# A change to a kernel

A Trainium2 kernel in raw Bass. Each change is traced through the code before it is run; then its result is given, and at the end why.

## The inputs

From the reference program:

~~~python
kernel_name = 'mk_early_fusion_d1_tok_img1024_r4_0dfabd'
~~~

The reference program's inputs, by name, type and shape:

~~~text
x: float32 [16, 3, 128, 128]
txt: float32 [16, 77, 256]
L0_tok_ln1_g: float32 [768]
L0_tok_ln1_b: float32 [768]
L0_tok_W: float32 [256, 768]
L0_tok_b: float32 [256]
L0_tok_ln2_g: float32 [256]
L0_tok_ln2_b: float32 [256]
L0_attn_wq: float32 [256, 256]
L0_attn_bq: float32 [256]
L0_attn_wk: float32 [256, 256]
L0_attn_bk: float32 [256]
L0_attn_wv: float32 [256, 256]
L0_attn_bv: float32 [256]
L0_attn_wp: float32 [256, 256]
L0_attn_bp: float32 [256]
L0_ffn_W1: float32 [8, 256, 512]
L0_ffn_b1: float32 [8, 512]
L0_ffn_W3: float32 [8, 256, 512]
L0_ffn_b3: float32 [8, 512]
L0_ffn_W2: float32 [8, 512, 256]
L0_ffn_b2: float32 [8, 256]
L0_ffn_Wg: float32 [256, 8]
L0_ffn_bg: float32 [8]
L0_ffn_Wf: float32 [256, 256]
L0_ffn_bf: float32 [256]
~~~

## The kernel

This version passes the check below. Parts that the changes do not touch are left out, as marked.

~~~python
import concourse.bass as bass
from concourse import mybir
from contextlib import ExitStack
from collections import namedtuple
import math
Step = namedtuple("Step", "j half quarter z x")
def early_fusion_block(nc, A, out):
    fp32 = mybir.dt.float32
    bf16 = mybir.dt.bfloat16
    fp16 = mybir.dt.float16
    ALU = mybir.AluOpType
    ACT = mybir.ActivationFunctionType
    AX = mybir.AxisListType
    P = 128
    B = 16
    C, PS = 3, 16
    G = 8
    IMG = G * G
    TXT = 77
    T = IMG + TXT
    TL = T - P
    N = B * T
    D = 256
    KD = D // P
    H, HD = 16, 16
    E, HID = 8, 512
    MH = HID // P
    NI = G
    NT = NI + (TXT + 7) // 8
    LAST = TXT - 8 * (NT - NI - 1)
    NP = NT * P
    EPS = 1e-5
    BIG = -1e30
    SCALE = HD ** -0.5
    FC = C * PS * PS // P
    QG = [(0, 0, 8), (0, 8, 8), (1, 0, 6), (1, 6, 5), (1, 11, 5), (2, 0, 16)]
    PART = [(0, IMG), (IMG, T - LAST), (T - LAST, T)]
    SROWS = 3 * HD
    TS = 160
    NS = 3
    WM = KD * HID
    WE = 2 * KD * HID + MH * D
    NST = (2 * N + E * (P - 1)) // P
    GG = [(0, 6), (6, 6), (12, 6)]
    GR = [(0, 12), (12, 6)]
    QR = H // KD * TL
    ORDER = list(range(NI, NT)) + list(range(NI))
    def tile_rows(i):
        return P if i < NT - 1 else B * LAST
    def flat_cols(v, g):
        part, b0, n = g
        return v.rearrange("p (b t) -> p b t", t=T)[:, b0:b0 + n, PART[part][0]:PART[part][1]]
    def tile_cols(v, g):
        part, b0, n = g
        if part == 0:
            return v[:, 0:NI * P].rearrange("p (w b hh) -> p b hh w", w=NI, b=B)[:, b0:b0 + n]
        if part == 1:
            return v[:, NI * P:(NT - 1) * P].rearrange("p (j b t) -> p b j t", b=B, t=8)[:, b0:b0 + n]
        o = (NT - 1) * P
        return v[:, o + LAST * b0:o + LAST * (b0 + n)].rearrange("p (b t) -> p b t", t=LAST)
    def tile_order(v, b, part):
        if part == 0:
            return v[:, :, 0:NI * P].rearrange("p k (w c) -> p k w c", c=P)[:, :, :, 8 * b:8 * b + 8].rearrange(
                "p k w hh -> p k hh w")
        if part == 1:
            return v[:, :, NI * P:(NT - 1) * P].rearrange("p k (j c) -> p k j c", c=P)[:, :, :, 8 * b:8 * b + 8]
        o = (NT - 1) * P + LAST * b
        return v[:, :, o:o + LAST]
    def dram_tile(v, i):
        if i < NI:
            return v[:, i:IMG:G, :]
        a = IMG + 8 * (i - NI)
        return v[:, a:min(a + 8, T), :]
    qk_dram = nc.dram_tensor("qk_scratch", (2, 2, D, N), fp16, kind="Internal").ap()
    x2_dram = nc.dram_tensor("x2_scratch", (NP, 2 * D), fp16, kind="Internal").ap()
    y_dram = nc.dram_tensor("y_scratch", (2 * NP + NST * P, D), fp32, kind="Internal").ap()
    v_dram = nc.dram_tensor("v_scratch", (B, T, 2 * H * (HD + 1)), fp16, kind="Internal").ap()
    ctx = ExitStack()
    with ctx:
        def sb(name, shape, dt=fp32):
            return ctx.enter_context(nc.sbuf_tensor(name, shape, dt))
        def sem(name):
            return ctx.enter_context(nc.semaphore(name))
# ... lines 84 to 92 left out
        before = sb("before", [P, P], bf16)
        jmask = sb("jmask", [P, 4])
        qsel = sb("qsel", [P, TL], fp16)
        bmask = sb("bmask", [P, H // KD])
        qtmp = sb("qtmp", [P, H // KD, TL])
        qsel2 = sb("qsel2", [P, TL])
        sel = sb("sel", [P, E, P], fp16)
        brow = sb("brow", [P, 2 * HID + D], fp16)
# ... lines 101 to 114 left out
        img = shared_a.rearrange("p (c y x) -> p c y x", c=C, y=PS)
        qk = shared_b.bitcast(fp16).rearrange("p (w s n) -> p w s n", w=4, s=2)
        xnT = shared_c[:, :].bitcast(fp16).rearrange("p (s k n) -> p s k n", s=2, k=KD)
        WU = WM // 2
        stage = sb("stage", [P, 2, WU])
        spare = weights[:, 21312:24576]
        SQ, SK = NS * H * TS // 2, NS * H * (T + 3) // 2
# ... lines 122 to 129 left out
        NB = 6
# ... lines 131 to 134 left out
        def ln1(f, w):
            k = NB + 4 * (f % C) + 2 * w + f // C
            return cols[:, k:k + 1]
# ... lines 138 to 140 left out
        BP, BF = range(2)
# ... lines 142 to 151 left out
        xn = sb("xn", [P, 2, D])
        vt = spare[:, 10 * D:10 * D + 2 * H * (HD + 1)].bitcast(fp16).rearrange("p (b s h d) -> p b s h d", b=2, s=2, h=H)
        Qs = arena[:, 0:SQ].bitcast(fp16).rearrange("p (z h t) -> p z h t", z=NS, h=H)
        Ks = arena[:, SQ:SQ + SK].bitcast(fp16).rearrange("p (z h t) -> p z h t", z=NS, h=H)
        def stack(t, b, heads, cols, first=0, end=P):
            return t[first:end, b % NS, heads, cols]
        pw = arena[:, SQ + SK:SQ + SK + H * P].bitcast(fp16).rearrange("p (s h q) -> p s h q", s=2, h=H)
        HQ = H // 4
# ... lines 160 to 162 left out
        VW = 2 * H * (HD + 1)
        Vm_flat = sb("Vm", [P, NS * VW], fp16)
        Vm = Vm_flat[:, :].rearrange("p (z s h d) -> p z s h d", z=NS, s=2, h=H)
        Vl = sb("Vl", [TL, NS, 2, H, HD + 1], fp16)
        mx = sb("mx", [P, 2, H])
        mxl = sb("mxl", [P, 4])
        mall = sb("mall", [P, 2, 2, H], fp16)
        mT = sb("mT", [2 * H, 2, T], fp16)
        pl_words = sb("pl", [P, 2 * H * TL])
        plw = sb("plw", [P, 2, 2, H, TL], fp16)
        shift = sb("shift", [P, 1])
        rd = sb("rd", [P, H])
# ... lines 175 to 188 left out
        def part_of(n, dt=fp32):
            a = at_word[0]
            at_word[0] += n
            return shared_c[:, a:a + n] if dt == fp32 else shared_c[:, a:a + n].bitcast(dt)
        NX = 4
# ... lines 194 to 197 left out
        sh = part_of(HID, fp16).rearrange("p (z n) -> p z n", z=2)
        sl = part_of(HID, fp16).rearrange("p (z n) -> p z n", z=2)
        yt = part_of(2 * D).rearrange("p (z d) -> p z d", z=2)
        gy = [t[:, 0:NT * D].rearrange("p (t d) -> p t d", t=NT) for t in (shared_c, arena)]
        fT = arena[:, X0:X0 + 2 * D].rearrange("p (z k n) -> p z k n", z=2, k=KD)
        NM = 4
        mt = arena[:, X0 + 2 * D:X0 + (2 + NM) * D].rearrange("p (z d) -> p z d", z=NM)
        ot = arena[:, X0 + (2 + NM) * D:X0 + (4 + NM) * D].rearrange("p (z d) -> p z d", z=2)
        i32 = mybir.dt.int32
        E0, EW = X0 + 9 * D, NT * E
        def per_expert(k, dt=fp32):
            t = arena[:, E0 + k * EW:E0 + (k + 1) * EW]
            return (t if dt == fp32 else t.bitcast(dt)[:, 0:EW]).rearrange("p (t e) -> p t e", e=E)
        lg, rk = per_expert(0), per_expert(1)
        chosen = per_expert(2, bf16)
        slots = per_expert(4)
        gs = sb("gs", [P, NT])
        CW = GR[0][1] * E * E
        cmp1, cmp2 = (Vm_flat[:, CW * k:CW * (k + 1)].bitcast(bf16).rearrange("p (t a b) -> p t a b", b=E, a=E) for k in range(2))
        pick = arena[:, E0 + 5 * EW:E0 + 7 * EW].rearrange("p (k t e) -> p k t e", k=2, t=NT)
        slot_f = sb("slot_f", [P, 2, NT])
        slot_i = sb("slot_i", [P, 2, NT], i32)
        tile_f = sb("tile_f", [P, 2, NT])
        tile_h = sb("tile_h", [P, 2, NT], fp16)
        place = sb("place", [P, 2, NT], fp16)
        jh = sb("jh", [P, NST], fp16)
        gate = sb("gate", [P, 2, NT])
        more = per_expert(3, bf16).rearrange("p t e -> p (t e)").rearrange("p (e t) -> p e t", e=E)
        tiles_of = sb("tiles_of", [P, E])
        before_e = pick[:, 0, 0:E, :]
        zero_dram = nc.dram_tensor("zero_scratch", (2, H, T), fp16, kind="Internal").ap()
        tbase = sb("tbase", [P, E])
        tend = sb("tend", [P, E])
        jge = attended[:, 0:NST * E].rearrange("p (j e) -> p j e", e=E)
        jcol = pl_words[:, 0:8 * NST].rearrange("p (r j) -> p r j", j=NST)
        src_i = sb("src_i", [P, NST], i32)
        dst_i = sb("dst_i", [P, NST], i32)
        tab = sb("tab", [1, NST], i32)
        ps = ctx.enter_context(nc.psum_tensor("ps", [P, 8 * 512], fp32))
        def bank(k, n=512):
            return ps[:, 512 * k:512 * k + n]
        s_ws = sem("wtok_in"); s_img = sem("image_in"); s_par = sem("params_in"); s_col = sem("columns_in"); s_row = sem("rows_in"); s_wt2 = sem("weights_in")
        s_txt = sem("text_in"); s_wf = sem("wf_in"); s_zero = sem("zeros_out"); s_vout = [sem("v_out0"), sem("v_out1")]; s_qkout = sem("qk_out")
        s_stack = [sem(f"stack_in{z}") for z in range(NS)]; s_v = [sem(f"values_in{z}") for z in range(NS)]; s_mrow = [sem("mrow_in0"), sem("mrow_in1")]
        s_we = [sem("expert_w_in0"), sem("expert_w_in1")]; s_out = [sem("out_done0"), sem("out_done1")]
        s_x2 = sem("x2_out"); s_xg = [sem(f"xg_in{z}") for z in range(NX)]; s_y = [sem("y_out0"), sem("y_out1")]
        s_gy = [sem(f"outputs_in{g}") for g in range(3)]
        c_const = sem("consts_ready"); c_id = sem("ident_ready"); c_i0 = sem("consts_step"); c_hb = sem("h_plus_bp"); c_hf = sem("h_plus_bf")
        c_w = sem("w_split"); c_x2l = sem("x2_lo"); c_br = sem("brow_step")
        d_ = sem("vector_steps"); d_h0 = sem("h_tail_zeroed")
        d_ve = sem("var_ready"); d_wg = sem("wT_scaled"); d_crow = sem("crow_ready")
        d_tok = sem("patch_normed"); d_emb = sem("embed_taken"); d_xn = sem("xn_ready"); d_xT = sem("xnT_lo"); d_w16 = sem("wqkv_lo"); d_v = sem("v_ready")
        d_lo = sem("qk_lo"); d_pl = sem("exp_lo"); d_bp = sem("bp_ready"); d_g = sem("image_scaled"); d_mx = sem("max_taken"); d_ml = sem("last_max_taken"); d_mc = sem("max_rows_split")
        d_mT = sem("mT_ready"); d_at = sem("attn_normed"); d_pr = sem("residual_measured"); d_r = sem("residual_added"); d_x2 = sem("xn2_ready")
        d_lg = sem("logits_shifted"); d_ch = sem("choice_ready");         d_tab = sem("table_ready"); d_oh = sem("pairs_marked"); d_xi = sem("rows_known")
        d_u = sem("u_ready"); d_sl = sem("s_lo"); d_sT = sem("sT_copied"); d_y = sem("y_ready")
        d_mt = sem("mixed_ready"); d_o = sem("o_ready")
        a_wt = sem("wT_copied"); a_sd = sem("std_ready"); a_tT = sem("patchT_copied"); a_xT = sem("xnT_copied")
        a_hi = sem("qk_hi"); a_vh = sem("v_hi"); a_w16 = sem("wqkv_hi"); a_ph = sem("exp_hi"); a_ex = sem("exp_done"); a_aT = sem("attnT_copied"); a_wh = sem("w_hi")
        a_x2 = sem("x2f_copied"); a_x2h = sem("x2_hi"); a_ge = sem("gate_exp"); a_xh = sem("x_hi"); a_t3 = sem("h3_copied")
        a_s = sem("silu_done"); a_sh = sem("s_hi"); a_b = sem("biases_copied"); a_m = sem("first_weighed"); a_fT = sem("mixT_copied")
        p_wt = sem("wT_done"); p_cr = sem("crow_done"); p_tT = sem("patchT_done"); p_emb = sem("embed_done")
        p_xT = sem("xnT_done"); p_v = sem("v_done"); p_qk = sem("qk_done"); p_S = sem("S_done"); p_St = sem("St_done")
        p_mT = sem("mT_done"); p_pv = sem("pv_done"); p_aT = sem("attnT_done"); p_pj = sem("proj_done")
        p_x2 = sem("x2T_done"); p_lg = sem("logits_done"); p_inv = sem("slots_inverted"); p_cnt = sem("counts_done")
        p_X = sem("xT_done"); p_H3 = sem("h3_done"); p_H1 = sem("h1_done"); p_T = sem("sT_done"); p_O = sem("y_done")
        p_b = sem("biasT_done"); p_bv = sem("bvWp_done"); p_fT = sem("mixT_done"); p_f = sem("final_done")
        NPAR = 9
        def at_least(eng, s, n):
            if not (isinstance(n, int) and n <= 0):
                eng.wait_ge(s, n)
        def step(j):
            return Step(j, j // 2, j // 4, j % 2, j % 4)
        def shifted_step(t, n):
            return Step(t.j + n, t.half + (t.z + n) // 2, t.quarter + (t.x + n) // 4, (t.z + n) % 2, (t.x + n) % 4)
        def over_tiles(eng, body):
            for j in range(3):
                body(step(j))
            with eng.Fori(0, (NST - 7) // 4) as i:
                for c in range(4):
                    body(Step(i * 4 + (3 + c), i * 2 + (3 + c) // 2, i + (3 + c) // 4, (3 + c) % 2, (3 + c) % 4))
            for j in range(NST - 4, NST):
                body(step(j))
        def is_step(t, *js):
            return isinstance(t.j, int) and t.j in js
        block = ctx.enter_context(nc.Block())
        def qk_bank(u):
            part, _, n = QG[u % len(QG)]
            m = PART[part][1] - PART[part][0]
            return bank(u % 4, n * m).rearrange("p (b t) -> p b t", b=n)
        @block.sync
        def _(sp):
            sp.dma_start(wtok[:, :, :], A["L0_tok_W"].rearrange("(m p) f -> p m f", p=P)).then_inc(s_ws, 16)
            for c in range(C):
                sp.dma_start(shared_a[:, 2048 * c:2048 * (c + 1)],
                             A["x"][:, c, :, :].rearrange("b (hh y) x -> b hh (y x)", y=PS)).then_inc(s_img, 16)
            sp.wait_ge(d_h0, 1)
            for j in range(NT - NI):
                i = NI + j
                sp.dma_start(h[0:tile_rows(i), i, :], A["txt"][:, 8 * j:min(8 * j + 8, TXT), :]).then_inc(s_txt, 16)
            for w, name in enumerate(("wq", "wk", "wv", "wp")):
                sp.dma_start(wqkv[:, w, :, :] if w < 3 else wp[:, :, :], A["L0_attn_" + name].rearrange("(k p) n -> p k n", p=P)).then_inc(s_wt2, 16)
            sp.dma_start(wg[:, :, :], A["L0_ffn_Wg"].rearrange("(k p) n -> p k n", p=P)).then_inc(s_wt2, 16)
            for n, i in enumerate(ORDER):
                sp.wait_ge(d_v, n + 1)
                sp.dma_start(dram_tile(v_dram, i), vt[0:tile_rows(i), n % 2, :, :, :].rearrange("p s h d -> p (s h d)")
                             ).then_inc(s_vout[n % 2], 16)
            sp.wait_ge(c_br, 4)
            sp.dma_start(zero_dram[:, :, :], Qs[SROWS:SROWS + 2, 0, :, 0:T]).then_inc(s_zero, 16)
            for w in range(4):
                sp.wait_ge(d_lo, len(QG) * (w + 1))
                for k in range(2):
                    sp.dma_start(qk_dram[w // 2, k, P * (w % 2):P * (w % 2) + P, :], qk[:, w, k, :]).then_inc(s_qkout, 16)
            sp.wait_ge(s_vout[0], 16 * (NT // 2))
            sp.wait_ge(s_vout[1], 16 * (NT // 2))
            sp.wait_ge(s_qkout, 16 * 8)
            sp.wait_ge(s_zero, 16)
            def load_stack(b):
                z = b % NS
                if b >= NS:
                    sp.wait_ge(p_St, 3 * (b - NS) + 3)
                    sp.dma_start(stack(Qs, b, slice(0, H), slice(0, T), SROWS, SROWS + 2), zero_dram[:, :, :]).then_inc(s_stack[z], 16)
                t0 = b * T
                for w, dst, parts in ((0, Qs, (0, 1, 0)), (1, Ks, (0, 0, 1))):
                    for r, s in enumerate(parts):
                        sp.dma_start(stack(dst, b, slice(0, H), slice(0, T), HD * r, HD * (r + 1)),
                                     qk_dram[w, s, :, t0:t0 + T].rearrange("(h d) t -> d h t", d=HD)
                                     ).then_inc(s_stack[z], 16)
                if b >= NS:
                    sp.wait_ge(p_pv, b - NS + 1)
                sp.dma_start(Vm[:, z, :, :, :].rearrange("p s h d -> p (s h d)"), v_dram[b, 0:P, :]).then_inc(s_v[z], 16)
                sp.dma_start(Vl[:, z, :, :, :].rearrange("p s h d -> p (s h d)"), v_dram[b, P:T, :]).then_inc(s_v[z], 16)
            def load_mrow(b):
                sp.wait_ge(d_mT, b + 1)
                sp.wait_ge(p_S, 3 * b + 3)
                sp.dma_start(stack(Qs, b, slice(0, H), slice(0, T), SROWS, SROWS + 2), mT[:, b % 2, :]).then_inc(s_mrow[b % 2], 16)
            load_stack(0)
            load_stack(1)
            load_mrow(0)
            load_stack(2)
            for b in range(B):
                if b + 1 < B:
                    load_mrow(b + 1)
                if b + NS < B:
                    load_stack(b + NS)
            sp.wait_ge(d_pl, 5 * B)
            sp.dma_start(wf[:, :, :], A["L0_ffn_Wf"].rearrange("(k p) n -> p k n", p=P)).then_inc(s_wf, 16)
            for g, (t0, n) in enumerate(GG):
                sp.wait_ge(c_x2l, g + 1)
                sp.dma_start(x2_dram[P * t0:P * (t0 + n), :].rearrange("(t p) n -> p t n", p=P),
                             x2hl[:, t0:t0 + n, :, :].rearrange("p t s d -> p t (s d)")).then_inc(s_x2, 16)
            sp.wait_ge(d_y, NST)
            sp.wait_ge(s_y[0], 16 * ((NST + 1) // 2))
            sp.wait_ge(s_y[1], 16 * (NST // 2))
            for g, (t0, n) in enumerate(GG):
                full = n if t0 + n < NT else n - 1
                for k in range(2):
                    o = NP * k + P * t0
                    sp.dma_start(gy[k][:, t0:t0 + full, :], y_dram[o:o + P * full, :].rearrange("(t p) d -> p t d", p=P)
                                 ).then_inc(s_gy[g], 16)
                    if full < n:
                        o += P * full
                        sp.dma_start(gy[k][0:tile_rows(NT - 1), NT - 1, :], y_dram[o:o + tile_rows(NT - 1), :]).then_inc(s_gy[g], 16)
            for i in range(NT):
                sp.wait_ge(d_o, i + 1)
                sp.dma_start(dram_tile(out, i), ot[0:tile_rows(i), i % 2, :]).then_inc(s_out[i % 2], 16)
            sp.wait_ge(s_out[0], 16 * (NT // 2))
            sp.wait_ge(s_out[1], 16 * (NT // 2))
        @block.gpsimd
        def _(pool):
            nc.gpsimd.memset(ones[:, :], 1.0)
            nc.gpsimd.memset(ident[:, :], 0.0).then_inc(c_i0, 1)
            pool.wait_ge(c_i0, 1)
            nc.gpsimd.affine_select(out=ident[:, :], in_=ident[:, :], compare_op=ALU.not_equal, fill=1.0, base=0,
                                    pattern=[[-1, P]], channel_multiplier=1).then_inc(c_id, 1)
            for k, name in ((BP, "L0_attn_bp"), (BF, "L0_ffn_bf")):
                pool.dma_start(rows_h[:, k, :], A[name].rearrange("(o n) -> o n", o=1).to_broadcast([P, D])).then_inc(s_par, 16)
            pool.dma_start(bg_row[:, :], A["L0_ffn_bg"].rearrange("(o n) -> o n", o=1).to_broadcast([P, E])).then_inc(s_par, 16)
            for p0 in (0, 32):
                for name, o, n in (("b1", 0, HID), ("b3", HID, HID), ("b2", 2 * HID, D)):
                    pool.dma_start(braw[p0:p0 + E, o:o + n], A["L0_ffn_" + name]).then_inc(s_par, 16)
            for t, v in ((identb, 0.0), (identh, 0.0), (mask_q, 0.0), (mask_k, 0.0), (mask_l, 0.0),
# ... lines 380 to 393 left out
            def select(t, op, fill, base, pattern, cm):
                return nc.gpsimd.affine_select(out=t, in_=t, compare_op=op, fill=fill, base=base, pattern=pattern,
                                               channel_multiplier=cm)
# ... lines 397 to 403 left out
            select(sel[:, :, :], ALU.not_equal, 1.0, 0, [[-1, E], [0, P]], 1)
            select(bmask[:, :], ALU.is_ge, 0.0, 0, [[-TL, H // KD]], 1)
            select(qtmp[:, :, :], ALU.not_equal, 1.0, 0, [[-TL, H // KD], [-1, TL]], 1)
            select(jmask[:, :], ALU.is_ge, 0.0, 0, [[-32, 4]], 1)
            select(qsel[:, :], ALU.not_equal, 1.0, 0, [[-1, TL]], 1)
            nc.gpsimd.tensor_copy(iota_f[:, :], iota_i[:, :]).then_inc(c_i0, 1)
            pool.wait_ge(c_i0, 3)
            select(sel[:, :, :], ALU.not_equal, 1.0, -32, [[-1, E], [0, P]], 1)
            select(bmask[:, :], ALU.is_ge, 0.0, TL - 1, [[TL, H // KD]], -1)
            nc.gpsimd.tensor_copy(posv[:, :], iota_f[:, 0:P])
            nc.gpsimd.tensor_copy(jh[:, :], jv)
            nc.gpsimd.tensor_scalar(place[:, 0, :], jv[:, 0:NT], 1.0, 1.0, ALU.mult, ALU.add)
            nc.gpsimd.tensor_scalar(place[:, 1, :], jv[:, 0:NT], 1.0, 1.0 + NT, ALU.mult, ALU.add)
            select(jmask[:, :], ALU.is_ge, 0.0, 31, [[32, 4]], -1)
            select(qsel[:, :], ALU.not_equal, 1.0, -32, [[-1, TL]], 1).then_inc(c_i0, 1)
            pool.wait_ge(c_i0, 4)
            select(qsel[:, :], ALU.not_equal, 1.0, -64, [[-1, TL]], 1).then_inc(c_i0, 1)
            pool.wait_ge(c_i0, 5)
            select(qsel[:, :], ALU.not_equal, 1.0, -96, [[-1, TL]], 1).then_inc(c_const, 1)
            pool.wait_ge(s_par, 16 * NPAR)
            nc.gpsimd.tensor_copy(brow[0:E, :], braw[0:E, :]).then_inc(c_br, 1)
# ... lines 425 to 429 left out
            pool.wait_ge(p_emb, NI)
            nc.gpsimd.memset(Qs, 0.0)
            nc.gpsimd.memset(Ks, 1.0).then_inc(c_br, 1)
            pool.wait_ge(d_xn, NT)
            pool.wait_ge(d_bp, 1)
            nc.gpsimd.tensor_tensor(h[:, :, :], h[:, :, :], rows_h[:, BP:BP + 1, :].to_broadcast([P, NT, D]), ALU.add).then_inc(c_hb, 1)
            def load_w(u):
                m = u // 2
                w = A["L0_ffn_W" + "132"[m % 3]][m // 3].rearrange("(k p) n -> p k n", p=P)
                k = w.shape[1] // 2
                pool.dma_start(stage[:, u % 2, :].rearrange("p (k n) -> p k n", k=k), w[:, k * (u % 2):k * (u % 2 + 1), :]
                               ).then_inc(s_we[u % 2], 16)
# ... lines 442 to 451 left out
            def gather(j):
                pool.indirect_dma_start(out=xg[:, j % NX, :], out_offset=None, in_=x2_dram[:, :],
                                        in_offset=bass.IndirectOffsetOnAxis(ap=src_i[:, j:j + 1], axis=0)).then_inc(s_xg[j % NX], 16)
            for g, (t0, n) in enumerate(GG):
                pool.wait_ge(a_x2h, g + 1)
                nc.gpsimd.tensor_tensor(x2hl[:, t0:t0 + n, 1, :], xn2[:, t0:t0 + n, :], x2hl[:, t0:t0 + n, 0, :], ALU.subtract
# ... lines 458 to 472 left out
        def _(act):
            for w, name in enumerate(("L0_tok_ln1_g", "L0_tok_ln1_b")):
                act.dma_start(lnraw[2 * w:2 * w + 2, :], A[name].rearrange("(hf n) -> hf n", hf=2)).then_inc(s_col, 16)
            for w, name in enumerate(("L0_attn_bq", "L0_attn_bk", "L0_attn_bv")):
                act.dma_start(bqkv_raw[2 * w:2 * w + 2, :], A[name].rearrange("(m p) -> m p", p=P)).then_inc(s_col, 16)
            for k, name in ((BTOK, "L0_tok_b"), (G2, "L0_tok_ln2_g"), (B2, "L0_tok_ln2_b")):
# ... lines 479 to 483 left out
            nc.scalar.copy(cols[:, :], bank(3)[:, 256:256 + NB + 4 * C]).then_inc(a_b, 1)
            for k, (lo, hi) in enumerate(((0, 2), (2, NI))):
                act.wait_ge(d_ve, k + 1)
                nc.scalar.activation(sd[:, lo:hi], ve[:, lo:hi], ACT.Sqrt).then_inc(a_sd, 1)
# ... lines 488 to 499 left out
            def values_hi(n):
                act.wait_ge(p_v, n + 1)
                if n >= 2:
                    act.wait_ge(s_vout[n % 2], 16 * (n // 2))
                m = tile_rows(ORDER[n])
                nc.scalar.copy(vt[0:m, n % 2, 0, :, 0:HD], bank(6 + n % 2, D)[0:m, :].rearrange("p (h d) -> p h d", h=H)).then_inc(a_vh, 1)
            act.wait_ge(c_const, 1)
            for n, i in enumerate(ORDER):
                if n == 2:
                    act.wait_ge(d_ve, 4)
# ... lines 510 to 520 left out
            for u in range(4 * len(QG)):
                w, g = u // len(QG), QG[u % len(QG)]
                act.wait_ge(p_qk, u + 1)
                nc.scalar.activation(flat_cols(qk[:, w, 0, :], g), qk_bank(u), ACT.Identity,
                                     bias=bqk[:, w:w + 1]).then_inc(a_hi, 1)
            def keep_attended(b):
                act.wait_ge(p_aT, b + 1)
                o = bank(7, KD * T).rearrange("p (k t) -> p k t", k=KD)
                nc.scalar.copy(tile_order(aT, b, 0), o[:, :, 0:IMG].rearrange("p k (hh w) -> p k hh w", w=G))
                nc.scalar.copy(tile_order(aT, b, 1), o[:, :, IMG:T - LAST].rearrange("p k (j t) -> p k j t", t=8))
                nc.scalar.copy(tile_order(aT, b, 2), o[:, :, T - LAST:T]).then_inc(a_aT, 1)
            for b in range(B):
                for hf in range(2):
                    act.wait_ge(p_St, 3 * b + hf + 1)
                    for q in range(2):
                        if 4 * b + 2 * hf >= 2:
                            act.wait_ge(d_pl, 5 * b + 2 * hf + q - 1 if hf else 5 * b - 2 + q)
                        nc.scalar.activation(pm[q], bank(2 + q), ACT.Exp, bias=shift[:, 0:1], scale=SCALE).then_inc(a_ex, 1)
                    if b and not hf:
                        act.wait_ge(p_pv, b)
                    for q in range(2):
                        act.wait_ge(a_ex, 5 * b + 2 * hf + q + 1)
                        nc.scalar.copy(pw[:, 0, HQ * (2 * hf + q):HQ * (2 * hf + q + 1), :].rearrange("p h q -> p (h q)"), pm[q]
                                       ).then_inc(a_ph, 1)
                act.wait_ge(p_St, 3 * b + 3)
                if b:
                    act.wait_ge(d_pl, 5 * b)
                nc.scalar.activation(pl_words[:, 0:H * TL], bank(4, H * TL), ACT.Exp, bias=shift[:, 0:1], scale=SCALE)
                nc.scalar.activation(pl_words[0:TL, H * TL:2 * H * TL], ps[0:TL, 2048 + H * TL:2048 + 2 * H * TL],
                                     ACT.Exp, bias=shift[0:TL, 0:1], scale=SCALE).then_inc(a_ex, 1)
                act.wait_ge(a_ex, 5 * b + 5)
                nc.scalar.copy(plw[:, 0, :, :, :].rearrange("p k h q -> p (k h q)"), pl_words[:, :]).then_inc(a_ph, 1)
# ... lines 553 to 559 left out
            def norm_root(g):
                t0, n = GG[g]
                act.wait_ge(d_ve, 6 + g)
                nc.scalar.activation(sd[:, t0:t0 + n], ve[:, t0:t0 + n], ACT.Sqrt).then_inc(a_sd, 1)
# ... lines 564 to 583 left out
            def take_x(t):
                act.wait_ge(p_X, t.j + 1)
                at_least(act, p_H1, t.j - 1)
                nc.scalar.copy(xt[:, t.z, :, :, :].rearrange("p s k n -> p (s k n)"), bank(3, D).bitcast(fp16)).then_inc(a_xh, 1)
            def expert(t):
                act.wait_ge(p_H3, t.j + 1)
                at_least(act, d_u, t.j)
                nc.scalar.copy(t3, bank(0)).then_inc(a_t3, 1)
                if not is_step(t, NST - 1):
                    take_x(shifted_step(t, 1))
                act.wait_ge(d_u, t.j + 1)
                at_least(act, d_sl, t.j - 1)
                nc.scalar.activation(ss[:, t.z, :], uu, ACT.Silu).then_inc(a_s, 1)
                act.wait_ge(a_s, t.j + 1)
                at_least(act, p_T, t.j - 1)
                nc.scalar.copy(sh[:, t.z, :], ss[:, t.z, :]).then_inc(a_sh, 1)
            take_x(step(0))
            over_tiles(act, expert)
            def weigh_first(i):
                act.wait_ge(s_gy[i // 6], 64 if i // 6 == 2 else 32)
                if i >= NM:
                    act.wait_ge(p_fT, i - NM + 1)
                m = tile_rows(i)
                nc.scalar.activation(mt[0:m, i % NM, :], gy[0][0:m, i, :], ACT.Copy, scale=gate[0:m, 0, i:i + 1]).then_inc(a_m, 1)
# ... lines 608 to 618 left out
        def _(dve):
            V = nc.vector
            steps = [0]
            def link(ins):
                steps[0] += 1
                ins.then_inc(d_, 1)
                dve.wait_ge(d_, steps[0])
            V.memset(h[:, NT - 1, :], 0.0).then_inc(d_h0, 1)
            dve.wait_ge(s_img, 16 * C)
            def patch_stats(lo, hi, wait):
                for i in range(lo, hi):
                    for c in range(C):
                        last = V.bn_stats(st[:, i, c, :], img[:, c, :, PS * i:PS * (i + 1)])
                link(last)
                for i in range(lo, hi):
                    last = V.bn_aggr(mv[:, i, :], st[:, i, :, :].rearrange("p a b -> p (a b)"))
                link(last)
                V.tensor_scalar(ve[:, lo:hi], mv[:, lo:hi, 1], EPS, None, ALU.add).then_inc(d_ve, 1)
                dve.wait_ge(a_sd, wait)
                link(V.reciprocal(rstd[:, lo:hi], sd[:, lo:hi]))
            def patch_norm(i):
                if i >= 2:
                    dve.wait_ge(p_tT, i - 1)
                V.tensor_scalar(tokn[:, i % 2, :].rearrange("p (c y x) -> p c y x", c=C, y=PS),
                                img[:, :, :, PS * i:PS * (i + 1)],
                                mv[:, i, 0:1], rstd[:, i:i + 1], ALU.subtract, ALU.mult).then_inc(d_tok, 1)
            def take_embed(i):
                dve.wait_ge(p_emb, i + 1)
                link(V.tensor_tensor(h[:, i, :], bank(i % 2, D), crow[:, :], ALU.add))
                V.bn_stats(st[:, i, 0, :], h[:, i, :]).then_inc(d_emb, 1)
            def norm_begin(lo, hi):
                for i in range(lo, hi):
                    last = V.bn_aggr(mv[:, i, :], st[:, i, 0, :])
                link(last)
                V.tensor_scalar(ve[:, lo:hi], mv[:, lo:hi, 1], EPS, None, ALU.add).then_inc(d_ve, 1)
            def norm_end(lo, hi, wait):
                dve.wait_ge(a_sd, wait)
                link(V.reciprocal(rstd[:, lo:hi], sd[:, lo:hi]))
# ... lines 657 to 667 left out
            link(V.tensor_tensor(crow[:, :], bank(3, D), rows[:, BTOK, :], ALU.add))
            dve.wait_ge(s_txt, 16 * (NT - NI))
            for i in range(NI):
                if i + 2 < NI:
# ... lines 672 to 683 left out
            def take_v(n):
                dve.wait_ge(a_vh, n + 1)
                m = tile_rows(ORDER[n])
                V.tensor_tensor(vt[0:m, n % 2, 1, :, 0:HD], bank(6 + n % 2, D)[0:m, :].rearrange("p (h d) -> p h d", h=H),
                                vt[0:m, n % 2, 0, :, 0:HD], ALU.subtract).then_inc(d_v, 1)
            def block_norm(n):
                i = ORDER[n]
                if n >= 2:
                    dve.wait_ge(p_xT, n - 1)
                V.tensor_scalar(xn[:, n % 2, :], h[:, i, :], mv[:, i, 0:1], rstd[:, i:i + 1],
                                ALU.subtract, ALU.mult).then_inc(d_xn, 1)
            def image_norms(n):
# ... lines 696 to 698 left out
                if n == 1:
# ... lines 700 to 702 left out
                    link(last)
                half = slice(0, NI // 2) if n % 2 == 0 else slice(NI // 2, NI)
                if n in (2, 3):
                    V.tensor_tensor(h[:, half, :], h[:, half, :], rows[:, G2:G2 + 1, :].to_broadcast([P, NI // 2, D]), ALU.mult).then_inc(d_g, 1)
# ... lines 707 to 717 left out
            def take_xT(n):
                dve.wait_ge(a_xT, n + 1)
                i, m = ORDER[n], tile_rows(ORDER[n])
                V.tensor_tensor(xnT[:, 1, :, P * i:P * i + m], bank(4 + n % 2, D).rearrange("p (k t) -> p k t", k=KD)[:, :, 0:m],
                                xnT[:, 0, :, P * i:P * i + m], ALU.subtract).then_inc(d_xT, 1)
# ... lines 723 to 732 left out
            for u in range(4 * len(QG)):
                w, g = u // len(QG), QG[u % len(QG)]
                dve.wait_ge(a_hi, u + 1)
                V.scalar_tensor_tensor(out=flat_cols(qk[:, w, 1, :], g), in0=qk_bank(u), scalar=bqk[:, w:w + 1],
                                       in1=flat_cols(qk[:, w, 0, :], g), op0=ALU.add, op1=ALU.subtract).then_inc(d_lo, 1)
            dve.wait_ge(p_bv, 1)
            dve.wait_ge(s_par, 16 * NPAR)
# ... lines 740 to 766 left out
            def normalise(b):
                dve.wait_ge(p_pv, b + 1)
                main = bank(5, H * (HD + 1)).rearrange("p (h d) -> p h d", h=H)
                rest = bank(6, H * (HD + 1))[0:QR, :].rearrange("p (k h d) -> p k h d", k=KD, d=HD + 1)
                V.reciprocal(rd[:, :], main[:, :, HD])
                link(V.reciprocal(rdl[0:QR, :], rest[:, :, 0, HD]))
                if b:
                    dve.wait_ge(p_aT, b)
                V.tensor_tensor(at[:, :, :], main[:, :, 0:HD], rd[:, :].unsqueeze(2).to_broadcast([P, H, HD]), ALU.mult)
                for k in range(KD):
                    last = V.scalar_tensor_tensor(out=atl[0:QR, k, :].rearrange("p (h d) -> p h d", d=HD), in0=rest[:, k, :, 0:HD],
                                                  scalar=rdl[0:QR, k:k + 1],
                                                  in1=bmask[0:QR, :].unsqueeze(2).to_broadcast([QR, H // KD, HD]),
                                                  op0=ALU.mult, op1=ALU.mult)
                last.then_inc(d_at, 1)
            def exp_lo(b, u):
                dve.wait_ge(a_ph, 5 * b + u + 1)
                if u < 4:
                    hs = slice(HQ * u, HQ * (u + 1))
                    V.tensor_tensor(pw[:, 1, hs, :].rearrange("p h q -> p (h q)"), pm[u % 2],
                                    pw[:, 0, hs, :].rearrange("p h q -> p (h q)"), ALU.subtract).then_inc(d_pl, 1)
                else:
                    V.tensor_tensor(plw[:, 1, :, :, :].rearrange("p k h q -> p (k h q)"), pl_words[:, :],
                                    plw[:, 0, :, :, :].rearrange("p k h q -> p (k h q)"), ALU.subtract).then_inc(d_pl, 1)
# ... lines 791 to 809 left out
            def residual_stats(i):
                dve.wait_ge(d_r, i + 1)
                V.bn_stats(st[:, i, 0, :], h[:, i, :]).then_inc(d_pr, 1)
            for g, (t0, n) in enumerate(GG):
                for i in range(t0, t0 + n):
                    dve.wait_ge(p_pj, i + 1)
# ... lines 816 to 823 left out
                for i in range(t0, t0 + n):
                    V.tensor_scalar(xn2[:, i, :], h[:, i, :], mv[:, i, 0:1], rstd[:, i:i + 1],
                                    ALU.subtract, ALU.mult).then_inc(d_x2, 1)
            for g, (t0, n) in enumerate(GR):
                t1 = t0 + n
                ln = lg[:, t0:t1, :]
# ... lines 830 to 871 left out
            M = 2 * NT
# ... lines 873 to 882 left out
            for m in range(M):
                V.tensor_scalar(pos_of[:, m, :], posv[:, :], slot_f[:, m // NT, m % NT:m % NT + 1], None, ALU.is_equal).then_inc(d_oh, 1)
            one = slice(0, 1)
            link(V.tensor_tensor(jge[one, :, :], jv[one, :].unsqueeze(2).to_broadcast([1, NST, E]),
                                 tend[one, :].unsqueeze(1).to_broadcast([1, NST, E]), ALU.is_ge))
# ... lines 888 to 904 left out
            def split_s(t):
                dve.wait_ge(a_sh, t.j + 1)
                at_least(dve, p_T, t.j - 1)
                V.tensor_tensor(sl[:, t.z, :], ss[:, t.z, :], sh[:, t.z, :], ALU.subtract).then_inc(d_sl, 1)
            def keep_sT(t):
                dve.wait_ge(p_T, t.j + 1)
                at_least(dve, p_O, t.j - 1)
                V.tensor_copy(sT[:, t.z, :, :, :].rearrange("p s m n -> p (s m n)"), bank(2).bitcast(fp16)).then_inc(d_sT, 1)
            def take_y(t):
                dve.wait_ge(p_O, t.j + 1)
                at_least(dve, s_y[t.z], t.half * 16)
                V.tensor_copy(yt[:, t.z, :], bank(4 + t.z, D)).then_inc(d_y, 1)
            def expert(t):
                if not is_step(t, 0):
                    keep_sT(shifted_step(t, -1))
                dve.wait_ge(a_t3, t.j + 1)
                dve.wait_ge(p_H1, t.j + 1)
                at_least(dve, a_s, t.j)
                V.tensor_tensor(uu, bank(1), t3, ALU.mult).then_inc(d_u, 1)
                if not is_step(t, 0):
                    take_y(shifted_step(t, -1))
                split_s(t)
# ... lines 927 to 930 left out
            def finish(i):
                dve.wait_ge(p_f, i + 1)
                if i >= 2:
                    dve.wait_ge(s_out[i % 2], 16 * (i // 2))
                m = tile_rows(i)
                V.tensor_tensor(ot[0:m, i % 2, :], bank(2 + i % 2, D)[0:m, :], h[0:m, i, :], ALU.add).then_inc(d_o, 1)
            def weigh_second(i):
                m = tile_rows(i)
                dve.wait_ge(a_m, i + 1)
                V.scalar_tensor_tensor(out=mt[0:m, i % NM, :], in0=gy[1][0:m, i, :], scalar=gate[0:m, 1, i:i + 1],
                                       in1=mt[0:m, i % NM, :], op0=ALU.mult, op1=ALU.add).then_inc(d_mt, 1)
# ... lines 942 to 948 left out
        def _(pe):
            mm = nc.tensor.matmul
            TERMS = ((0, 0), (0, 1), (1, 0))
# ... lines 952 to 967 left out
            def bias_through_weights():
                pe.wait_ge(d_wg, 2 * FC)
                for f in range(FC):
                    last = mm(bank(3, D), ones[:, :], wTb[:, f, :], start=(f == 0), stop=(f == FC - 1))
                last.then_inc(p_cr, 1)
            def embed(i):
                pe.wait_ge(a_tT, i + 1)
                if i >= 2:
                    pe.wait_ge(d_emb, i - 1)
                for f in range(FC):
                    ch = f * P
                    last = mm(bank(i % 2, D), tT[:, i % 2, ch:ch + P], wTg[:, f, :], start=(f == 0), stop=(f == FC - 1))
                last.then_inc(p_emb, 1)
# ... lines 981 to 995 left out
            def values(n):
                i = ORDER[n]
                pe.wait_ge(d_xT, n + 1)
                if n >= 2:
                    pe.wait_ge(d_v, n - 1)
                r = tile_rows(i)
                for k in range(KD):
                    for x, y in TERMS:
                        last = mm(bank(6 + n % 2, D)[0:r, :], xnT[:, x, k, P * i:P * i + r], w16[:, y, 2, k, :],
                                  start=(k + x + y == 0), stop=(k == KD - 1 and x == 1))
                last.then_inc(p_v, 1)
# ... lines 1007 to 1035 left out
            def scores(b, part):
                z = b % NS
                if part == 0:
                    pe.wait_ge(s_stack[z], 16 * (6 + 7 * (b // NS)))
                if part:
                    pe.wait_ge(d_mx, 2 * b + part)
# ... lines 1042 to 1065 left out
            def shifted(b, part):
# ... lines 1067 to 1070 left out
                if part < 2:
                    for q in range(2):
# ... lines 1073 to 1076 left out
                        last = mm(bank(2 + q), identb[:, :], mask_k[:, :].unsqueeze(1).to_broadcast([P, 4, P]), start=False, stop=True)
                    last.then_inc(p_St, 1)
                    return
                for hd in range(H):
# ... lines 1081 to 1086 left out
                last = mm(o, identb[0:TL, 0:TL], mask_k[0:TL, 0:TL].unsqueeze(1).to_broadcast([TL, H, TL]), start=False, stop=True)
                last.then_inc(p_St, 1)
            def maxrows(b):
                pe.wait_ge(d_mc, b + 1)
                if b >= 2:
                    pe.wait_ge(d_at, b - 1)
                o = bank(5)[0:2 * H, 512 - T:512]
                mm(o[:, 0:P], mall[:, 0, :, :].rearrange("p s h -> p (s h)"), identh[:, :], start=True, stop=True)
                mm(o[:, P:T], mall[:, 1, :, :].rearrange("p s h -> p (s h)"), qsel[:, :], start=True, stop=True).then_inc(p_mT, 1)
            def weigh_main(b):
# ... lines 1097 to 1099 left out
                pe.wait_ge(d_mT, min(b + 2, B))
                pe.wait_ge(s_v[z], 32 * (b // NS + 1))
                main = bank(5, H * (HD + 1)).rearrange("p (h d) -> p h d", h=H)
                for hd in range(H):
# ... lines 1104 to 1108 left out
            def weigh_rest(b):
                z = b % NS
                HK = H // KD
                pe.wait_ge(d_pl, 5 * b + 5)
                for k in range(KD):
                    o = bank(6)[0:QR, HK * (HD + 1) * k:HK * (HD + 1) * (k + 1)]
                    hs = slice(HK * k, HK * (k + 1))
                    for x, y in TERMS:
                        mm(o, plw[:, x, 0, hs, :].rearrange("p h q -> p (h q)"),
                           Vm[:, z, y, hs, :].rearrange("p h d -> p (h d)"), start=(x + y == 0), stop=False)
                        last = mm(o, plw[0:TL, x, 1, hs, :].rearrange("p h q -> p (h q)"),
                                  Vl[:, z, y, hs, :].rearrange("p h d -> p (h d)"), start=False, stop=(x == 1))
                last.then_inc(p_pv, 1)
            def attended(b):
                pe.wait_ge(d_at, b + 1)
                if b:
                    pe.wait_ge(a_aT, b)
                o = bank(7, KD * T).rearrange("p (k t) -> p k t", k=KD)
                for k in range(KD):
                    tr(o[:, k, 0:P], at[:, :, :].rearrange("p h d -> p (h d)")[:, P * k:P * (k + 1)], ident[:, :])
                    last = mm(o[:, k, P:T], atl[0:QR, k, :], qsel2[0:QR, :], start=True, stop=True)
                last.then_inc(p_aT, 1)
# ... lines 1131 to 1155 left out
            def project(i):
                if i >= 4:
                    pe.wait_ge(d_r, i - 3)
                m = tile_rows(i)
                for k in range(KD):
                    last = mm(bank((0, 1, 6, 7)[i % 4], D)[0:m, :], aT[:, k, P * i:P * i + m], wp[:, k, :], start=(k == 0),
                              stop=(k == KD - 1))
                last.then_inc(p_pj, 1)
            def logits(i):
                pe.wait_ge(a_x2, i + 1)
                g = i // GR[0][1]
                c = E * (i - GR[g][0])
                for k in range(KD):
                    last = mm(bank(4 + g)[:, c:c + E], x2f[:, i % 2, k, :], wg[:, k, :], start=(k == 0),
                              stop=(k == KD - 1))
                last.then_inc(p_lg, 1)
            def rows_of(g):
                pe.wait_ge(d_ch, g + 1)
                o = bank(6, (NT + 1) * E).rearrange("p (t e) -> p t e", e=E)
                t0, n = GR[g]
                for i in range(t0, t0 + n):
                    m = tile_rows(i)
                    mm(o[:, i, :], before[0:m, :], chosen[0:m, i, :], start=(i == 0), stop=False)
                    last = mm(o[:, i + 1:NT + 1, :], onesb[0:m, :], chosen[0:m, i, :].unsqueeze(1).to_broadcast([m, NT - i, E]),
                              start=False, stop=(i == NT - 1))
                if g == len(GR) - 1:
                    last.then_inc(p_cnt, 1)
            def norm_logits(g):
                t0, n = GG[g]
                for i in range(t0, t0 + n):
                    pe.wait_ge(d_x2, i + 1)
                    if i >= 2:
                        pe.wait_ge(a_x2, i - 1)
                    for k in range(KD):
                        last = tr(bank(2 + i % 2)[:, P * k:P * (k + 1)], xn2[:, i, P * k:P * (k + 1)], ident[:, :])
                    last.then_inc(p_x2, 1)
                    if i:
                        logits(i - 1)
# ... lines 1194 to 1209 left out
            def transpose_x(t):
                pe.wait_ge(s_xg[t.x], t.quarter * 16 + 16)
                for c in range(2 * KD):
                    last = tr(bank(3, D).bitcast(fp16)[:, P * c:P * (c + 1)], xg[:, t.x, P * c:P * (c + 1)], identh[:, :])
                last.then_inc(p_X, 1)
            def hidden(o, e, w, z, done):
                mm(o, sel[:, bass.ds(e, 1), :].rearrange("p e n -> p (e n)"), brow[:, HID * w:HID * (w + 1)], start=True, stop=False)
                for k in range(KD):
                    c = KD * HID * w + HID * k
                    for x, s in ((0, 0), (0, 1), (1, 0)):
                        last = mm(o, xt[:, z, x, k, :], wres[:, s, bass.ds(e, 1), c:c + HID].rearrange("p e n -> p (e n)"),
                                  start=False, stop=(k == KD - 1 and x == 1))
                last.then_inc(done, 1)
            def transpose_s(t):
                pe.wait_ge(d_sl, t.j + 1)
                at_least(pe, d_sT, t.j)
                for s, src in enumerate((sh, sl)):
                    for m in range(MH):
                        o = P * (MH * s + m)
                        last = tr(bank(2).bitcast(fp16)[:, o:o + P], src[:, t.z, P * m:P * (m + 1)], identh[:, :])
                last.then_inc(p_T, 1)
            def expert_out(t, e):
                pe.wait_ge(d_sT, t.j + 1)
                at_least(pe, d_y, t.j - 1)
                o = bank(4 + t.z, D)
                mm(o, sel[:, bass.ds(e, 1), :].rearrange("p e n -> p (e n)"), brow[:, 2 * HID:2 * HID + D], start=True, stop=False)
                for m in range(MH):
                    c = 2 * KD * HID + D * m
                    for x, s in ((0, 0), (0, 1), (1, 0)):
                        last = mm(o, sT[:, t.z, x, m, :], wres[:, s, bass.ds(e, 1), c:c + D].rearrange("p e n -> p (e n)"),
                                  start=False, stop=(m == MH - 1 and x == 1))
                last.then_inc(p_O, 1)
            def expert_of(t):
                return pe.value_load(tab[0:1, bass.ds(t.j, 1)], min_val=0, max_val=E - 1)
# ... lines 1244 to 1268 left out
            expert_out(step(NST - 1), held["last"])
            pe.wait_ge(s_wf, 16)
            def final(i):
                pe.wait_ge(a_fT, i + 1)
                if i >= 2:
                    pe.wait_ge(d_o, i - 1)
                m = tile_rows(i)
                for k in range(KD):
                    last = mm(bank(2 + i % 2, D)[0:m, :], fT[:, i % 2, k, 0:m], wf[:, k, :], start=(k == 0), stop=(k == KD - 1))
                last.then_inc(p_f, 1)
# ... lines 1279 to 1290 left out
_INS = ['x', 'txt', 'L0_tok_ln1_g', 'L0_tok_ln1_b', 'L0_tok_W', 'L0_tok_b', 'L0_tok_ln2_g', 'L0_tok_ln2_b',
# ... lines 1292 to 1294 left out
def kernel(**inputs):
# ... lines 1296 to 1301 left out
    for name in _INS:
        a = _np.ascontiguousarray(inputs[name])
        arrays[f"in_{name}"] = a
        args[name] = nc.dram_tensor(f"in_{name}", a.shape, _mybir.dt.from_np(a.dtype), kind="ExternalInput").ap()
    out = nc.dram_tensor("out_0", (16, 141, 256), _mybir.dt.float32, kind="ExternalOutput").ap()
# ... lines 1307 to 1310 left out
~~~

## The check

Each version is built for the chip and then run in the instruction-level simulator with its race detector on. The run must end, and the outputs must be finite and agree with the reference within bounds. A version can fail by a data race, a semaphore race, a deadlock, NaN or inf, wrong values, a read of memory that it has not written, or a refusal by the build. The simulator fills memory that was never written with NaN and refuses most reads of bytes that still belong to an earlier tile.

## Change 1, to the kernel above

~~~diff
--- before.py
+++ after.py
@@ -304,37 +304,46 @@
                              ).then_inc(s_vout[n % 2], 16)
             sp.wait_ge(c_br, 4)
             sp.dma_start(zero_dram[:, :, :], Qs[SROWS:SROWS + 2, 0, :, 0:T]).then_inc(s_zero, 16)
+            def load_side(b, w):
+                for r, s in enumerate(((0, 1, 0), (0, 0, 1))[w]):
+                    sp.dma_start(stack((Qs, Ks)[w], b, slice(0, H), slice(0, T), HD * r, HD * (r + 1)),
+                                 qk_dram[w, s, :, b * T:(b + 1) * T].rearrange("(h d) t -> d h t", d=HD)
+                                 ).then_inc(s_stack[b % NS], 16)
+            def load_values(b):
+                z = b % NS
+                sp.dma_start(Vm[:, z, :, :, :].rearrange("p s h d -> p (s h d)"), v_dram[b, 0:P, :]).then_inc(s_v[z], 16)
+                sp.dma_start(Vl[0:TL, z, :, :, :].rearrange("p s h d -> p (s h d)"), v_dram[b, P:T, :]).then_inc(s_v[z], 16)
+            def load_stack(b):
+                sp.wait_ge(p_St, 3 * (b - NS) + 3)
+                sp.dma_start(stack(Qs, b, slice(0, H), slice(0, T), SROWS, SROWS + 2), zero_dram[:, :, :]).then_inc(s_stack[b % NS], 16)
+                load_side(b, 0)
+                load_side(b, 1)
+                sp.wait_ge(p_pv, b - NS + 1)
+                load_values(b)
             for w in range(4):
+                if w == 3:
+                    sp.wait_ge(s_qkout, 16 * 4)
+                    load_side(0, 0)
+                    load_side(1, 0)
                 sp.wait_ge(d_lo, len(QG) * (w + 1))
                 for k in range(2):
                     sp.dma_start(qk_dram[w // 2, k, P * (w % 2):P * (w % 2) + P, :], qk[:, w, k, :]).then_inc(s_qkout, 16)
             sp.wait_ge(s_vout[0], 16 * (NT // 2))
             sp.wait_ge(s_vout[1], 16 * (NT // 2))
+            load_values(0)
+            load_values(1)
+            load_side(2, 0)
+            sp.wait_ge(s_zero, 16)
             sp.wait_ge(s_qkout, 16 * 8)
-            sp.wait_ge(s_zero, 16)
-            def load_stack(b):
-                z = b % NS
-                if b >= NS:
-                    sp.wait_ge(p_St, 3 * (b - NS) + 3)
-                    sp.dma_start(stack(Qs, b, slice(0, H), slice(0, T), SROWS, SROWS + 2), zero_dram[:, :, :]).then_inc(s_stack[z], 16)
-                t0 = b * T
-                for w, dst, parts in ((0, Qs, (0, 1, 0)), (1, Ks, (0, 0, 1))):
-                    for r, s in enumerate(parts):
-                        sp.dma_start(stack(dst, b, slice(0, H), slice(0, T), HD * r, HD * (r + 1)),
-                                     qk_dram[w, s, :, t0:t0 + T].rearrange("(h d) t -> d h t", d=HD)
-                                     ).then_inc(s_stack[z], 16)
-                if b >= NS:
-                    sp.wait_ge(p_pv, b - NS + 1)
-                sp.dma_start(Vm[:, z, :, :, :].rearrange("p s h d -> p (s h d)"), v_dram[b, 0:P, :]).then_inc(s_v[z], 16)
-                sp.dma_start(Vl[:, z, :, :, :].rearrange("p s h d -> p (s h d)"), v_dram[b, P:T, :]).then_inc(s_v[z], 16)
             def load_mrow(b):
                 sp.wait_ge(d_mT, b + 1)
                 sp.wait_ge(p_S, 3 * b + 3)
                 sp.dma_start(stack(Qs, b, slice(0, H), slice(0, T), SROWS, SROWS + 2), mT[:, b % 2, :]).then_inc(s_mrow[b % 2], 16)
-            load_stack(0)
-            load_stack(1)
+            load_side(0, 1)
+            load_side(1, 1)
             load_mrow(0)
-            load_stack(2)
+            load_side(2, 1)
+            load_values(2)
             for b in range(B):
                 if b + 1 < B:
                     load_mrow(b + 1)
~~~

### Trace

1. Hunks in order.
 - The new helper `load_side(b, w)` holds three loads from `qk_dram[w, ...]` into rows 0..47 of Qs or Ks, slot b % 3, on `s_stack[b % NS]`.
 - The new `load_values(b)` loads Vm and Vl on `s_v[z]`.
 - `load_stack(b)` is moved up and now serves only b >= 3.
 - Inside `for w in range(4)`, at w == 3, `sp.wait_ge(s_qkout, 16 * 4)` is added, then `load_side(0, 0)` and `load_side(1, 0)`.
 - After the `s_vout` waits come `load_values(0)`, `load_values(1)` and `load_side(2, 0)`. The `s_zero` and `s_qkout` 128 waits follow.
 - The first three stacks become `load_side(0, 1)`, `load_side(1, 1)`, `load_mrow(0)`, `load_side(2, 1)`, `load_values(2)`.

2. Index of `qk_dram`. The stores write `qk_dram[w // 2, k, P * (w % 2):...]`. So w = 0 and 1 fill entry 0 (q, both channel halves), and w = 2 and 3 fill entry 1 (k). `load_side(b, 0)` reads all 256 channels of entry 0, for s = 0, 1, 0. It therefore needs four stores: (w=0,k=0), (0,1), (1,0), (1,1). Four stores give 64 when all are finished, which matches the constant in the new wait.

3. Does 64 identify those four stores? Walk the loop.
 - w = 0: waits `d_lo` 6, issues 2 stores, possible total 32.
 - w = 1: waits `d_lo` 12, issues 2, possible total 64.
 - w = 2: waits `d_lo` 18, issues 2, possible total 96.
 - w = 3: the new wait comes before its own stores but after those of w = 2.
 Six stores that increment `s_qkout` are therefore outstanding at the wait, and no wait on `s_qkout` stands between the w = 1 stores and the w = 2 stores. The 64 may be made of any mixture of 96 increments.

4. Could queue order on SP rescue this? Each store has 128 partitions on the SBUF side and 128 rows on the DRAM side, so 16 engines each post +1. The Trainium skill's page "DMA: Bandwidth & Descriptors" says that engines finish independently, that completion is not FIFO per issuing engine, and that when transfers in flight share one semaphore, later ones' early completions can fill the count of an earlier one. With numbers: ten engines that have finished all six stores give 60, and four more increments among the other six engines give 64. Those six engines should have given 24 increments for the first four stores and have given only 4. Parts of entry 0 are then unwritten when the wait passes. The strong ordering holds within one engine only, so it does not close this.

5. Does another wait order those stores before the loads? The next lines are `load_side(0, 0)` and `load_side(1, 0)`, issued at once. `d_lo` counts the vector engine's subtractions that produce `qk`; it shows that the source is ready, not that a store has landed. `s_vout` and `s_zero` count other transfers. `load_side(2, 0)` also stands before `sp.wait_ge(s_qkout, 16 * 8)`. So the three q-side loads depend on the 64 alone. In practice the w = 0 and 1 stores were issued a whole group of six projections earlier than w = 2 and are probably done, but timing orders nothing. The result is a wait that different increments can meet, with an unordered DRAM read-after-write behind it.

6. K side: `load_side(0, 1)`, `(1, 1)` and `(2, 1)` follow the wait for 128, the sum of all eight stores. No mixture is possible, and entry 1 is complete.

7. Is the destination Qs ready at w == 3? `sp.wait_ge(c_br, 4)` precedes the loop, and `nc.gpsimd.memset(Ks, 1.0).then_inc(c_br, 1)` follows the Qs memset on Pool. The old loads rested on the same wait for this. Some `c_br` lines are left out, so the exact count cannot be re-added.

8. Does `load_side(0, 0)` collide with the store into `zero_dram`? That DMA reads `Qs[SROWS:SROWS + 2, 0, ...]`, partitions 48 and 49. The loads write partitions 0..15, 16..31 and 32..47, which are disjoint. The first overwrite of partitions 48..49 is `load_mrow(0)`, and `sp.wait_ge(s_zero, 16)` is still ahead of it.

9. Could arena bytes still have another user while w = 3 is projected? Qs was zeroed before `c_br` reached 4, so a tenant still needing older contents would already have lost them. The printed projection output goes to `qk` in shared_b, a different tensor. Its projection lines on PE are left out, and nothing printed points to arena there.

10. `load_values(0)` and `(1)` read `v_dram`. Both `s_vout` waits ask 16 * 9 each, and 18 stores alternate over two semaphores, so both are full totals. Vm and Vl have their own storage. `Vl[0:TL, ...]` with TL = 13 is the whole tensor.

11. Semaphore totals for the consumers. Stacks 0..2 get 3 + 3 = 6 increments of 16, and `scores` waits `16 * (6 + 7 * (b // NS))`, so 96. For b = 3, `load_stack` adds 1 + 6 = 7, giving 208. The last b = 15 in slot 0 gives 96 + 5 * 112 = 656 = 16 * 41. `s_v` gets 32 per batch. All agree.

12. Removed waits and deadlock. The `if b >= NS` guards vanish, but `load_stack` is now called only with b + 3, so `p_St` 3(b-NS)+3 and `p_pv` b-NS+1 still apply: b = 3 gives 3 and 1. `load_mrow(0)` waits `d_mT` 1 and `p_S` 3, needing only stacks 0 and 1, whose loads are all issued by then. Stack 2 came after `load_mrow(0)` before as well. The wait of 64 depends only on issued stores, so there is no cycle.

13. Operands: the loads are plain fp16 copies from DRAM to SBUF with the same access patterns as before, issued from SP. No new space is taken.

14. Weighing. The placement, counts, destinations and deadlock questions close. One fault remains: `sp.wait_ge(s_qkout, 16 * 4)` with 96 possible increments outstanding. It is present on every schedule as an ambiguity, while stale data would be only possible. The ambiguous wait is met before the loads of `qk_dram` it fails to order, so the forecast is a semaphore race, with the DRAM data race as the near alternative.

Verdict before the run: it fails with a semaphore race (chance of passing: 7 in 100).

### Result

The version failed with a semaphore race.

~~~text
SemaphoreRace: SP (I-120) waits for semaphore $111 qk_out >= 64, which can be met by SP (I-111) (incremented it to 16), SP (I-112) (incremented it to 32), SP (I-114) (incremented it to 48), SP (I-115) (incremented it to 64) and also by SP (I-114) (incremented it to 48), SP (I-115) (incremented it to 64), SP (I-117) (incremented it to 80), SP (I-118) (incremented it to 96): on hardware the wait may pass after either.
~~~

## Trying a fix

Steps 3 and 4 found this: `qk_out >= 64` can be met by I-111, I-112, I-114 and I-115, or by a mixture with I-117 and I-118, the w = 2 stores. The wait must precede those stores, so that only four increments are outstanding.

~~~diff
--- before.py
+++ after.py
@@ -322,5 +322,5 @@
                 load_values(b)
             for w in range(4):
-                if w == 3:
+                if w == 2:
                     sp.wait_ge(s_qkout, 16 * 4)
                     load_side(0, 0)
~~~

At w = 2 only four stores have been issued, so 64 is their full total, and the later increments are ordered after the wait. That one wait also covers `load_side(2, 0)`. Counts and space are unchanged. The q loads now start one group earlier; `c_br` 4 still precedes them. The remaining risk is a left-out user of the arena bytes during projection, which is unlikely because the fills of Qs and Ks come before it. Chance of passing: 90 in 100.

The patched version passed the check.

The run confirms that the wait at w == 2 removes the ambiguity. It cures the fault and keeps the early q loads; the w = 2 stores now wait for the q stores to land, which gives up that overlap. "The wait must precede those stores" is too strong: at w == 3 a wait for 96 would also be a full total. The left-out arena users remained a guess, and the patched version was not run on a chip.

## Why change 1 failed

By the Trainium skill's page "DMA: Bandwidth & Descriptors", DMA completion is not FIFO per issuing engine, and DMAs that share a semaphore can fill each other's counts. Before the change every load from `qk_dram` stood behind `sp.wait_ge(s_qkout, 16 * 8)`, the total of all eight stores. On a chip, `load_side(0, 0)` could read rows of `qk_dram` not yet landed, so harm is possible; change 1 was not run on a chip.

The trace in hindsight. The forecast was right. Step 3 decided it by counting 96 possible increments against a wait of 64, and step 4 closed the queue-order escape. The patched version bears out steps 6 to 13 as far as the check goes, including the early writes into Qs. Steps 7 and 9 rested partly on left-out lines (`c_br` increments, PE projection code). The unordered read named in step 5 is absent from the patched version: increments of the w = 2 stores are ordered after the wait, so 64 names the four q stores alone.

To carry over. When a wait asks for a partial count on a DMA semaphore, add up every transfer on that semaphore that is not ordered after the wait. If the sum exceeds the count, the wait names the transfers it needs only where the surplus increments are ordered after the ones it counts.
